# A change to a kernel

A Trainium2 kernel in raw Bass for eight cores. Each change is traced through the code before it is run; then its result is given, and at the end why.

## The inputs

From the reference program:

~~~python
kernel_name = 'mk_recurrent_d1_jaxref_1024_6fef3e'
def setup_inputs(seed: int = 0):
    np.random.seed(seed)
    _w = jnp.asarray
    def _L0_attn_setup():
        import jax, jax.numpy as jnp
        import numpy as np
        DIM = 1024
        NUM_HEADS = 16
        HEAD_DIM = DIM // NUM_HEADS
        EPS = 1e-06
        def _apply_rope(q, k):
            B, N, H, D = q.shape
            half = D // 2
            freqs = 1.0 / 10000 ** (jnp.arange(0, half, dtype=jnp.float32) / half)
            t = jnp.arange(N, dtype=jnp.float32)
            freqs = jnp.outer(t, freqs)
            emb = jnp.concatenate([freqs, freqs], axis=-1)
            cos = jnp.cos(emb)[None, :, None, :]
            sin = jnp.sin(emb)[None, :, None, :]
            def rot(x):
                x1, x2 = (x[..., :half], x[..., half:])
                return jnp.concatenate([-x2, x1], axis=-1)
            return (q * cos + rot(q) * sin, k * cos + rot(k) * sin)
        def _rmsnorm(x, scale):
            var = jnp.mean(jnp.square(x.astype(jnp.float32)), axis=-1, keepdims=True)
            return (x * jax.lax.rsqrt(var + EPS) * scale).astype(x.dtype)
        key = jax.random.key(seed)
        ks = jax.random.split(key, 6)
        B, N = (4, 2048)
        x = jax.random.normal(ks[0], (B, N, DIM), dtype=jnp.float32)
        lim_qkv = float(np.sqrt(6.0 / (DIM + 3 * DIM)))
        w_qkv = jax.random.uniform(ks[1], (DIM, 3 * DIM), jnp.float32, -lim_qkv, lim_qkv)
        q_scale = jnp.ones((HEAD_DIM,), jnp.float32)
        k_scale = jnp.ones((HEAD_DIM,), jnp.float32)
        lim_p = float(np.sqrt(6.0 / (DIM + DIM)))
        w_proj = jax.random.uniform(ks[2], (DIM, DIM), jnp.float32, -lim_p, lim_p)
        b_proj = jnp.zeros((DIM,), jnp.float32)
        return {'x': x, 'w_qkv': w_qkv, 'q_scale': q_scale, 'k_scale': k_scale, 'w_proj': w_proj, 'b_proj': b_proj}
    _L0_attn_in = _L0_attn_setup()
    def _L0_ffn_setup():
        import jax, jax.numpy as jnp
        import numpy as np
        DIM = 1024
        HIDDEN = 3072
        SCALE = 1.0 / 127.0
        def _dequant(w_int, dtype):
            return w_int.astype(dtype) * jnp.asarray(SCALE, dtype)
        key = jax.random.key(seed)
        k_x, k_g, k_u, k_d = jax.random.split(key, 4)
        x = jax.random.normal(k_x, (4, 2048, DIM), dtype=jnp.float32)
        w_gate = jax.random.randint(k_g, (HIDDEN, DIM), -127, 128, dtype=jnp.int32)
        w_up = jax.random.randint(k_u, (HIDDEN, DIM), -127, 128, dtype=jnp.int32)
        w_down = jax.random.randint(k_d, (DIM, HIDDEN), -127, 128, dtype=jnp.int32)
        return {'x': x, 'w_gate': w_gate, 'w_up': w_up, 'w_down': w_down}
    _L0_ffn_in = _L0_ffn_setup()
    _d = {
        "L0_attn_x": _L0_attn_in["x"],
        "L0_attn_w_qkv": _L0_attn_in["w_qkv"],
        "L0_attn_q_scale": _L0_attn_in["q_scale"],
        "L0_attn_k_scale": _L0_attn_in["k_scale"],
        "L0_attn_w_proj": _L0_attn_in["w_proj"],
        "L0_attn_b_proj": _L0_attn_in["b_proj"],
        "L0_ffn_w_gate": _L0_ffn_in["w_gate"],
        "L0_ffn_w_up": _L0_ffn_in["w_up"],
        "L0_ffn_w_down": _L0_ffn_in["w_down"],
    }
    _x0 = _d["L0_attn_x"]
    _d["L0_attn_x"] = jax.random.normal(jax.random.fold_in(jax.random.key(seed), 1), (4, 8192, 1024), dtype=_x0.dtype)
    del _x0
    return _d
~~~

## The kernel

This version passes the check below. Parts that the changes do not touch are left out, as marked.

~~~python
import numpy as np
import concourse.bass as bass
import concourse.mybir as mybir
from concourse.bass_utils import run_bass_kernel_spmd
F32 = mybir.dt.float32
BF16 = mybir.dt.bfloat16
I32 = mybir.dt.int32
AF = mybir.ActivationFunctionType
ALU = mybir.AluOpType
AXX = mybir.AxisListType.X
D = 1024
HD = 64
HID = 3072
NTOT = 8192
NOWN = 4096
TT = 512
NT = NTOT // TT
NTO = NOWN // TT
NC = D // 128
NPAIR = 8
NPG = 4
NQT = NTO
NCH = NTOT // 128
# ... lines 24 to 31 stand in the diff
        self.sem = sem
        self.n = 0
    def up(self, ins):
        ins.then_inc(self.sem, 1)
        self.n += 1
# ... lines 37 to 53 stand in the diff
    def add_load(self, pg, t):
        self.loads.append((pg, t))
        return len(self.loads) - 1
    def add_job(self, pg, t, kind, s):
# ... lines 58 to 65 stand in the diff
            j = self.add_job(0, t, 1, s)
            prep += [("h", j, 0), ("h", j, 1)]
        for pg in range(1, NPG):
            for t in range(NT):
# ... lines 70 to 73 left out
                if t < NTO:
                    q = self.add_job(pg, t, 1, s)
                    prep += [("h", q, 0), ("h", q, 1)]
                prep.append(("v", vn, 1, s))
# ... lines 78 to 150 stand in the diff
                self.last_of_load[self.jobs[s[1]][3]] = s
            elif s[0] == "v":
                self.last_of_load[s[3]] = s
        self.last_job_of_load, self.job_no = {}, {}
        for j, (pg, t, kind, s) in enumerate(self.jobs):
# ... lines 156 to 175 stand in the diff
                if s[2]:
                    post(i + 1, ("ra", s[1]), ("rb", s[1]), ("rc", s[1]), ("rd", s[1]))
# ... lines 178 to 180 left out
                post(i + 6, ("re", s[1], 0), ("re", s[1], 1))
            elif s[0] == "v" and s[2]:
                self.pool[i + 1].append(("vs", s[1]))
            elif s[0] == "g" and s[1] % 2:
                self.act[i + 2].append(("th", s[1] // 2))
                post(i + 4, ("ww", s[1] // 2))
            elif s[0] == "d" and s[2] == 2:
                self.act[i + 2].append(("ty", s[1]))
                post(i + 4, ("gy", s[1]))
            elif s[0] == "o":
                post(i + 1, ("ox", s[1], s[2]))
        cost = {"nz": 0.85, "na": 0.7, "zr": 0.85, "no": 0.7, "ra": 1.35, "rb": 0.7, "rc": 1.35,
                "rd": 0.7, "re": 0.7, "ww": 1.25, "gy": 0.7, "ox": 0.7}
# ... lines 194 to 207 stand in the diff
                self.dve[i].append(s)
# ... lines 209 to 215 left out
                elif s[0] == "ox":
# ... lines 217 to 223 stand in the diff
            e = seen[("ev",) + s]
            if s[0] == "u":
# ... lines 226 to 235 stand in the diff
                assert seen[("no", Q)] < seen[("ev", "pv", 4 * Q + 8)]
        self.loads_on_sync()
    def loads_on_sync(self):
        sy = self.sync
# ... lines 240 to 244 left out
        for P in range(NPAIR):
# ... lines 246 to 253 left out
            if P:
# ... lines 255 to 263 stand in the diff
            wave[self.at[("u", NHC * (ft - 1) - 1)] + 1].append(("xn", ft))
        for n in range(NHC * NTO):
            wave[f0 - 6 if n < 4 else self.at[("g", n - 4)] + 1].append(("wg", n))
# ... lines 267 to 273 stand in the diff
        for qt in range(NQT):
            Q = NQT * (NPAIR - 1) + qt
# ... lines 276 to 286 left out
def build_program():
# ... lines 288 to 309 left out
    plan = Plan()
    jobs, loads = plan.jobs, plan.loads
    from contextlib import ExitStack
    with ExitStack() as es:
        E = es.enter_context
        def sb(name, cols, dt):
            return E(nc.sbuf_tensor(name, [128, cols], dt))
        onesD = sb("onesD", 128, BF16)
        bones = sb("bones", 128, BF16)
        onesz = sb("onesz", 32, BF16)
# ... lines 320 to 333 left out
        vb = sb("vb", NTOT, BF16)
# ... lines 335 to 338 left out
        def at(byte, cols, dt=BF16):
            n = cols if dt == BF16 else 2 * cols
            o = byte // 2
            assert o + n <= PH
            sl = ph[:, o:o + n]
            return sl if dt == BF16 else sl.bitcast(dt)
        def three(ap, n):
            return ap.rearrange("p (c n) -> p c n", n=n)
        w = [three(at(0, 6144), 768), three(at(12288, 6144), 768)]
# ... lines 348 to 371 stand in the diff
        wp = at(0, NC * D)
        ob = [three(at(24576, 4096), TT), three(at(32768, 4096), TT)]
# ... lines 374 to 385 left out
        pf = [E(nc.psum_tensor("pf0", [128, 512], F32)), E(nc.psum_tensor("pf1", [128, 512], F32))]
        def sbank(k):
            return psc[:, 512 * k:512 * (k + 1)]
        def sem(name):
            return E(nc.semaphore(name))
        def sems(name, n):
            return [sem("%s%d" % (name, k)) for k in range(n)]
        s_con, s_wp, s_x0 = sem("s_con"), sem("s_wp"), sems("s_x0", 4)
        s_xf, s_cs, s_w, s_xp = sems("s_xf", 3), sems("s_cs", 3), sems("s_w", 2), sems("s_xp", 2)
        s_k, s_v, s_q = sems("s_k", 4), sems("s_v", 4), sems("s_q", 8)
        s_xn, s_wg, s_wu, s_wd = sems("s_xn", 2), sems("s_wg", 4), sems("s_wu", 4), sems("s_wd", 2)
        s_ob, s_ox = sems("s_ob", 2), sems("s_ox", 2)
# ... lines 398 to 400 left out
        p_s1, p_s2, p_h, p_b, p_v = (sem(x) for x in ("p_s1", "p_s2", "p_h", "p_b", "p_v"))
        p_s, p_f, p_o = (sem(x) for x in ("p_s", "p_f", "p_o"))
        a_c, a_m, a_ms, a_rstd, a_xb, a_xsq, a_raw, a_sq, a_v, a_rk, a_ln = (
            sem(x) for x in ("a_c", "a_m", "a_ms", "a_rstd", "a_xb", "a_xsq", "a_raw", "a_sq",
                             "a_v", "a_rk", "a_ln"))
        a_exp, a_th, a_ty = (sem(x) for x in ("a_exp", "a_th", "a_ty"))
        v_c, v_con, v_var, v_b, v_ln, v_ro, v_ks = (
            sem(x) for x in ("v_c", "v_con", "v_var", "v_b", "v_ln", "v_ro", "v_ks"))
        v_f, v_o, v_nz, v_ww, v_gy, v_ox, v_ot, q_sq = (
            sem(x) for x in ("v_f", "v_o", "v_nz", "v_ww", "v_gy", "v_ox", "v_ot", "q_sq"))
        NPJ = NT + 1
        def ev(s):
            return plan.event[s] + 1
        def slot(g):
            return ring[:, (g % RING) * 1024:(g % RING) * 1024 + 1024]
# ... lines 416 to 427 left out
        def _(sy):
# ... lines 429 to 499 left out
            sy.wait_ge(p_s2, NT)
# ... lines 501 to 507 stand in the diff
                        if n < NT + 2:
                            sy.wait_ge(p_v, 2 * (n - 1))
                            sy.wait_ge(p_h, 2 * NPJ)
                        else:
                            sy.wait_ge(p_f, ev(plan.last_of_load[n - 2]))
# ... lines 513 to 601 left out
        def _(gp):
# ... lines 603 to 605 left out
            def squares(j, f):
                gp.wait_ge(v_f, ev(("h", j, f)))
                if j - 2 >= NPJ:
                    gp.wait_ge(p_f, ev(("b", j - 2)))
                else:
                    gp.wait_ge(p_b, min(j - 1, NPJ))
                gp.tensor_tensor(out=sq[j % 2][f][:, :], in0=raw[j % 2][f][:, :],
# ... lines 613 to 619 stand in the diff
                        if pg == 2:
                            gp.wait_ge(p_f, ev(plan.last_of_load[NT + NTO - 2]))
                        elif pg == 3:
                            gp.wait_ge(p_f, ev(plan.last_of_load[NT + NTO - 2 + NT]))
# ... lines 624 to 651 left out
                    elif s[0] == "os":
                        Q = s[1]
# ... lines 654 to 657 left out
                    elif s[0] == "gs":
                        ft, dd = divmod(s[1], NC)
                        gp.wait_ge(v_gy, s[1] + 1)
                        gp.dma_start(out=g_scr[ft][:, dd, :], in_=gst[:, :]).then_inc(g_g, 16)
                    elif s[0] == "xs":
                        _, qt, oo = s
                        k = NC * qt + oo
                        gp.wait_ge(v_ot, k + 1)
                        gp.dma_start(out=out_fm[oo * 128:(oo + 1) * 128, qt * TT:(qt + 1) * TT],
# ... lines 667 to 695 stand in the diff
                    te.wait_ge(a_xb, u + 1)
# ... lines 697 to 709 left out
                if u >= 2:
# ... lines 711 to 717 stand in the diff
                    if t == 0:
                        te.wait_ge(s_w[0], 16)
                    for n, j in enumerate(plan.pre_jobs[t]):
                        for f in range(2):
# ... lines 722 to 733 stand in the diff
                if c == 0:
                    te.wait_ge(s_q[qt], 64 * (P + 1))
                if qt == 0 and c % 16 == 0:
                    te.wait_ge(s_k[c // 16], 64 * (P + 1))
# ... lines 738 to 746 left out
            def pv(g):
                Q, c = divmod(g, NCH)
                P, qt = divmod(Q, NQT)
                first, last = g % 16 == 0, g % 16 == 15
                if first:
                    te.wait_ge(v_f, plan.before[("pv", g // 16)])
                    if qt == 0:
                        te.wait_ge(s_v[c // 16], 16 * (P + 1))
                te.wait_ge(a_exp, g + 1)
                pr = slot(g)
                out = pf[plan.bank[("pv", g // 16)]]
                te.matmul(out[0:64, :], vb[:, c * 128:c * 128 + 64], pr[:, 0:512],
                          start=first, stop=last, tile_position=(0, 0))
                i = te.matmul(out[64:128, :], vb[:, c * 128 + 64:(c + 1) * 128],
# ... lines 761 to 817 stand in the diff
            te.wait_ge(a_raw, 2 * NPJ)
            te.wait_ge(a_v, 2 * NT)
# ... lines 820 to 837 stand in the diff
            te.wait_ge(a_exp, NU)
            te.wait_ge(s_wp, 16)
            te.wait_ge(s_ob[qt % 2], 16 * (qt // 2 + 1))
            for oo in range(NC):
                if oo == 6:
                    te.wait_ge(v_f, ev(("pv", NB - 1)))
                elif oo == 7:
                    te.wait_ge(v_f, ev(("z", NB - 1)))
                for dd in range(NPAIR - 1):
                    te.matmul(outs[oo], wp[:, dd * D + oo * 128:dd * D + (oo + 1) * 128],
                              ob[qt % 2][:, dd, :], start=dd == 0, stop=False)
            te.wait_ge(v_o, NPAIR * NQT)
            dd = NPAIR - 1
# ... lines 851 to 855 left out
        def _(sc):
# ... lines 857 to 878 left out
            for u in range(NT + 2):
# ... lines 880 to 901 left out
                if u >= 2:
                    for j in plan.pre_jobs[u - 2]:
                        sc.wait_ge(p_b, j + 1)
                        if j:
                            sc.wait_ge(a_rk, j)
# ... lines 907 to 915 stand in the diff
                    for n, j in enumerate(plan.pre_jobs[t]):
                        for f in range(2):
                            sc.wait_ge(p_h, 2 * j + f + 1)
# ... lines 919 to 925 left out
                        if n == 0:
                            for f in range(2):
# ... lines 928 to 930 left out
                                sc.activation(
                                    out=vst[:, :, 2 * f:2 * f + 2, :],
                                    in_=sbank(4 + f).rearrange("p (c q d) -> p q c d", c=2, q=2),
# ... lines 934 to 940 stand in the diff
                    sc.wait_ge(p_s, g + 1)
                    if g >= RING and (g - RING) % 16 == 0:
                        sc.wait_ge(p_f, ev(("z", (g - RING) // 16)))
                    b = 2 * (g % 3)
                    sc.activation(out=slot(g), in_=psc[:, 512 * b:512 * b + 1024], func=AF.Exp,
                                  bias=cbias[:, 0:1], scale=1.0).then_inc(a_exp, 1)
                for s in plan.act[i]:
                    if s[0] == "lk":
# ... lines 949 to 960 stand in the diff
                        if not ffn:
                            ffn = True
                            sc.preload_act_table_set("exp_and_others")
                            sc.wait_ge(v_ks, len(jobs))
# ... lines 965 to 971 stand in the diff
                        sc.wait_ge(v_f, ev(("d", m, 2)))
# ... lines 973 to 977 left out
        def _(ve):
# ... lines 979 to 1008 left out
            def rope(j, step):
# ... lines 1010 to 1013 left out
                if step == 0:
# ... lines 1015 to 1017 left out
                    else:
# ... lines 1019 to 1026 stand in the diff
                        out=mm[1][:, :], in0=r1[:, :], scalar=s1, in1=si, op0=ALU.mult,
# ... lines 1028 to 1034 stand in the diff
                                                    in1=c, op0=ALU.mult, op1=ALU.mult))
                    read["m3"] = tick.up(ve.scalar_tensor_tensor(
                        out=mm[3][:, :], in0=r0[:, :], scalar=s0, in1=si, op0=ALU.mult,
# ... lines 1038 to 1044 stand in the diff
                    ve.wait_ge(a_rk, j + 1)
                    ve.wait_ge(v_ro, j + 1)
# ... lines 1047 to 1056 stand in the diff
                if u < NT:
                    ve.wait_ge(p_s2, u + 1)
                    ve.wait_ge(a_ms, u + 1)
                    ve.scalar_tensor_tensor(out=vrow, in0=sbank(1), scalar=1.0 / D, in1=vrow,
                                            op0=ALU.mult, op1=ALU.subtract).then_inc(v_var, 1)
# ... lines 1062 to 1108 left out
            def evict(s):
# ... lines 1110 to 1117 left out
                elif s[0] == "v":
                    _, vn, f, _ = s
                    stored_v(ve, vn)
                    ve.tensor_copy(out=vst[:, :, 2 * f:2 * f + 2, :],
# ... lines 1122 to 1129 stand in the diff
                    if n == 0:
                        ve.wait_ge(v_ks, len(jobs))
# ... lines 1132 to 1140 stand in the diff
                    n = s[1]
                    ve.wait_ge(v_ww, n // 2 + 1)
                    ft, hh = divmod(n, NHC)
# ... lines 1144 to 1179 left out
            def stage(s):
# ... lines 1181 to 1203 left out
                elif s[0] == "no":
                    Q = s[1]
# ... lines 1206 to 1215 left out
                elif s[0] == "ww":
                    n = s[1]
                    ve.wait_ge(a_th, n + 1)
# ... lines 1219 to 1225 stand in the diff
                    ve.wait_ge(a_ty, m + 1)
# ... lines 1227 to 1231 left out
                elif s[0] == "ox":
# ... lines 1233 to 1239 stand in the diff
            for s in (("nz", Q, 0), ("nz", Q, 1), ("na", Q), ("zr", Q, 0), ("zr", Q, 1),
                      ("zr", Q, 2), ("zr", Q, 3), ("no", Q)):
                stage(s)
            outs = [sbank(k) for k in range(6)]
            outs += [pf[plan.bank[(x, NB - 1)]][:, :] for x in ("pv", "z")]
            for oo in range(NC):
                k = NC * (NQT - 1) + oo
                ve.wait_ge(p_o, oo + 1)
                product(k, NQT - 1, oo, outs[oo]).then_inc(v_ox, 1)
                ve.wait_ge(v_ox, oo + 1)
                residual(k, NQT - 1, oo)
    return nc
def _rope_tables(npos):
    half = 32
# ... lines 1254 to 1277 left out
    for pg in range(NPG):
# ... lines 1279 to 1312 left out
        in_maps.append(dict(x_t=np.ascontiguousarray(xt), wq_t=wq_t, wp_t=wp_t,
                            b_projt=b_projt, scl4=scl4, sclr=sclr, wg_t=wg_t, wu_t=wu_t,
                            wd_t=wd_t, cs_t=np.ascontiguousarray(c_c)))
# ... lines 1316 to 1322 left out
~~~

## The check

Each version is built for the chip and then run in the instruction-level simulator with its race detector on. The run must end, and the outputs must be finite and agree with the reference within bounds. A version can fail by a data race, a semaphore race, a deadlock, NaN or inf, wrong values, a read of memory that it has not written, or a refusal by the build. The simulator fills memory that was never written with NaN and refuses most reads of bytes that still belong to an earlier tile.

## Change 1, to the kernel above

~~~diff
--- before.py
+++ after.py
@@ -24,8 +24,10 @@
 NU = NPAIR * NQT * NCH
 NB = NU // 16
 NI = NB * 8
+NL = NI + 8
 RING = 24
 NHC = HID // 128
+NFG = NTO * (2 * NHC + 3 * NC)
 Q127 = float(1.0 / 127.0)
 class Tick:
     def __init__(self, sem):
@@ -37,17 +39,17 @@
         return self.n
     def hold(self, eng):
         eng.wait_ge(self.sem, self.n)
-SLOT = (1, 3, 6, 7)
-PVS = {0: (0, 6), 2: (6, 11), 4: (11, 16)}
+LAG = 6
 class Plan:
     def __init__(self):
         self.jobs = [(0, 0, 0, 0), (0, 0, 1, 0)] + [(0, t, 0, t) for t in range(1, NT)]
         self.loads = [(0, t) for t in range(NT)]
         self.pre_jobs = [[0, 1]] + [[t + 1] for t in range(1, NT)]
-        self.dve = [[] for _ in range(NI + 2)]
-        self.act = [[] for _ in range(NI + 2)]
-        self.pool = [[] for _ in range(NI + 4)]
-        self.sync = [[] for _ in range(NI + 4)]
+        self.pe = [[] for _ in range(NL)]
+        self.dve = [[] for _ in range(NL)]
+        self.act = [[] for _ in range(NL)]
+        self.pool = [[] for _ in range(NL + 2)]
+        self.sync = [[] for _ in range(NL + 2)]
         self.fill()
         self.number()
         self.place()
@@ -58,8 +60,6 @@
         self.jobs.append((pg, t, kind, s))
         return len(self.jobs) - 1
     def fill(self):
-        slots = [2, 3] + [8 * v + 4 + r for v in range(NB) for r in SLOT]
-        slots = [i for i in slots if i < NI + 2]
         prep = []
         for t in range(1, NTO):
             s = self.add_load(0, t)
@@ -78,73 +78,82 @@
         ffn = []
         for ft in range(NTO):
             n0 = NHC * ft
-            ffn += [("g", n0), ("g", n0 + 1)]
+            ffn += [("g", n0 + n) for n in range(4)]
             for n in range(0, NHC, 2):
-                if n + 2 < NHC:
-                    ffn += [("g", n0 + n + 2), ("g", n0 + n + 3)]
+                if n + 4 < NHC:
+                    ffn += [("g", n0 + n + 4), ("g", n0 + n + 5)]
                 ffn += [("u", n0 + n), ("u", n0 + n + 1)]
             for m in range(NC * ft, NC * (ft + 1)):
                 ffn += [("d", m, 0), ("d", m, 1), ("d", m, 2)]
+        outs = {}
+        for qt in range(NQT - 1):
+            w0 = 4 * (NQT * (NPAIR - 1) + qt) + 5
+            per = 2 if qt < NQT - 2 else 3
+            for oo in range(NC):
+                outs.setdefault(w0 + oo // per, []).append(("o", qt, oo))
+        end = 4 * NQT * (NPAIR - 1) + 3
         self.at = {}
-        self.group_at = {}
         due = []
-        def put(i, s):
-            self.at[s] = i
-            self.group_at.setdefault(i, []).append(s)
-        i, todo = 0, list(prep)
-        while todo or due:
-            v, j = divmod(i - 4, 8)
-            ready = [x for x in due if x[0] <= i]
-            if i in slots and todo:
-                s = todo[0]
-                if not (s[0] == "h" and s[1] >= NT + 3 and
-                        self.at.get(("b", s[1] - 2), NI) > i - (4 if s[2] == 0 else 6)):
-                    todo.pop(0)
-                    put(i, s)
+        start = None
+        for v in range(-1, NB):
+            mine = []
+            while prep and len(mine) < 4 and sum(x[0] == "h" for x in mine + prep[:1]) < 4:
+                mine.append(prep.pop(0))
+            if not prep and not mine and not due and start is None:
+                start = v + 1
+            if start is not None and start <= v < end:
+                done = (v - start) * NFG // (end - start)
+                mine = ffn[done:(v + 1 - start) * NFG // (end - start)]
+            mine += outs.get(v, [])
+            self.part(v, mine, due)
+    def part(self, v, groups, due):
+        i0 = 8 * v + LAG
+        steps = []
+        if v >= 0:
+            steps = [(("pv", v), k, 16) for k in range(16)] + [(("z", v), k, 8) for k in range(8)]
+        for s in groups:
+            steps += [(s, k, 8) for k in range(8)]
+        total, k = len(steps), 0
+        for r in range(8):
+            i = i0 + r
+            upto = total * (r + 1) // 8
+            if v < 0:
+                upto = 0 if r < 4 else total * (r - 3) // 4
+            elif r < 4:
+                upto = max(upto, 6 * (r + 1))
+            else:
+                upto = max(upto, 24 + (total - 24) * (r - 3) // 4 if total < 48 else upto)
+            while k < upto:
+                s, n, of = steps[k]
+                self.pe[i].append((s, n))
+                if n == of - 1:
+                    self.at[s] = i
                     if s[0] == "h" and s[2]:
                         due.append((i + 3, ("b", s[1])))
-            if j in (5, 7) and v >= 0 and ready:
-                put(i, due.pop(0)[1])
-            i += 1
-        start = i + 8
-        out0 = 8 * (4 * ((NPAIR - 1) * NQT + 1) + 1) + 4
-        free = [x for x in slots if start <= x < out0 - 16]
-        assert len(free) >= len(ffn), (len(free), len(ffn))
-        for n, s in enumerate(ffn):
-            put(free[n * len(free) // len(ffn)], s)
-        for qt in range(NQT - 1):
-            first = 8 * (4 * ((NPAIR - 1) * NQT + qt + 1) + 1) + 4
-            free = [x for x in slots if x >= first and x not in self.group_at]
-            for oo in range(NC):
-                put(free[oo], ("o", qt, oo))
+                k += 1
+            if v >= 0 and due and due[0][0] <= i:
+                s = due.pop(0)[1]
+                self.pe[i] += [(s, 0), (s, 1)]
+                self.at[s] = i
     def number(self):
+        steps = {"pv": 16, "b": 2}
         self.event, self.bank, self.before = {}, {}, {}
-        last = [0, 0]
-        left = [-2, -1]
+        last, left = [0, 0], [-2, -1]
         held = None
-        n = 0
-        for i in range(NI + 2):
-            v, j = divmod(i - 4, 8)
-            if j == 0 and v >= 0:
-                held = 0 if left[0] < left[1] else 1
-                self.bank[("pv", v)] = held
-                self.before[("pv", v)] = last[held]
-            todo = list(self.group_at.get(i, []))
-            if j == 4 and v >= 0:
-                todo.insert(0, ("pv", v))
-            elif j == 5 and v >= 0:
-                todo.insert(0, ("z", v))
-            for s in todo:
-                self.event[s] = len(self.event)
-                if s[0] == "pv":
-                    b, held = held, None
-                else:
+        for i in range(NL):
+            for s, k in self.pe[i]:
+                if k == 0:
                     b = 1 - held if held is not None else (0 if left[0] < left[1] else 1)
-                    self.bank[s] = b
-                    self.before[s] = last[b]
-                last[b] = len(self.event)
-                left[b] = n
-                n += 1
+                    self.bank[s], self.before[s] = b, last[b]
+                    if s[0] != "b":
+                        held = b
+                if k == steps.get(s[0], 8) - 1:
+                    b = self.bank[s]
+                    left[b] = len(self.event)
+                    self.event[s] = len(self.event)
+                    last[b] = len(self.event)
+                    if s[0] != "b":
+                        held = None
         self.last_of_load = {}
         for s in self.event:
             if s[0] == "h":
@@ -156,20 +165,16 @@
             self.job_no[(pg, t, kind)] = j
             self.last_job_of_load[s] = j
     def place(self):
-        ready = [[] for _ in range(NI + 12)]
+        ready = [[] for _ in range(NL + 12)]
         def post(i, *items):
-            ready[min(i, NI + 1)].extend(items)
+            ready[min(i, NL - 1)].extend(items)
         for s in self.event:
-            if s[0] == "pv":
-                i = 8 * s[1] + 8
-            elif s[0] == "z":
-                i = 8 * s[1] + 9
+            i = self.at[s]
+            if s[0] == "z":
                 if s[1] % 4 == 3 and s[1] < NB - 1:
                     Q = s[1] // 4
                     post(i + 1, ("nz", Q, 0), ("nz", Q, 1), ("na", Q), ("zr", Q, 0),
                          ("zr", Q, 1), ("zr", Q, 2), ("zr", Q, 3), ("no", Q))
-            else:
-                i = self.at[s]
             self.dve[i].append(("ev",) + s)
             if s[0] == "h":
                 self.pool[i + 1].append(("sq", s[1], s[2]))
@@ -194,14 +199,14 @@
         queue, later = [], []
         self.done = {}
         room = 0.0
-        for i in range(NI + 2):
+        for i in range(NL):
             queue += [s for s in ready[i] if s[0] not in ("zr", "no")]
             later += [s for s in ready[i] if s[0] in ("zr", "no")]
             room = 2.1 + min(0.0, room) - 0.75 * len(self.dve[i])
             while queue or later:
                 first = queue or later
                 c = cost[first[0][0]]
-                if room < 0.5 * c and i <= NI:
+                if room < 0.5 * c and i < NL - 1:
                     break
                 s = first.pop(0)
                 room -= c
@@ -217,7 +222,7 @@
                     self.pool[i + 1].append(("xs", s[1], s[2]))
         assert not queue and not later
         seen = {}
-        for i in range(NI + 2):
+        for i in range(NL):
             for k, s in enumerate(self.dve[i]):
                 seen[s] = (i, k)
         for s in self.at:
@@ -226,10 +231,12 @@
                 assert seen[("ww", s[1] // 2)] < e
             elif s[0] == "h" and s[1] >= NT + 3:
                 assert seen[("rd", s[1] - 2)] < e
-            elif s[0] == "b" and s[1] >= NT + 3:
-                assert seen[("re", s[1] - 2, 1)] < seen[("ra", s[1])]
-            elif s[0] == "g" and s[1] >= 4:
-                assert seen[("ww", s[1] // 2 - 2)] < e
+            elif s[0] == "b":
+                if s[1] >= NT + 4:
+                    assert seen[("re", s[1] - 3, 1)] < seen[("ra", s[1])]
+                assert seen[("rd", s[1])] < seen[("re", s[1], 0)]
+            elif s[0] == "g" and s[1] >= 6:
+                assert seen[("ww", s[1] // 2 - 3)] < e
         for Q in range(NPAIR * NQT - 1):
             assert seen[("na", Q)] < seen[("ev", "z", 4 * Q + 4)]
             if Q < NPAIR * NQT - 2:
@@ -255,9 +262,9 @@
                 for c4 in range(4):
                     g = NCH * (NQT * P - 1) + 16 * c4 + 15
                     sy[g // 2 + 1].append(("kb", P, c4))
-                    sy[8 * (g // 16) + 9].append(("vb", P, c4))
+                    sy[self.at[("pv", g // 16)] + 1].append(("vb", P, c4))
         f0 = self.at[("g", 0)]
-        wave = [[] for _ in range(NI + 4)]
+        wave = [[] for _ in range(NL + 2)]
         wave[f0 - 6] += [("xn", 0)]
         wave[f0 + 4] += [("xn", 1)]
         for ft in range(2, NTO):
@@ -267,7 +274,7 @@
             wave[f0 - 6 if n < 4 else self.at[("u", n - 4)] + 1].append(("wu", n))
         for m in range(NC * NTO):
             wave[f0 + 8 if m < 2 else self.at[("d", m - 2, 2)] + 1].append(("wd", m))
-        for i in range(NI + 4):
+        for i in range(NL + 2):
             sy[i] += wave[i]
         end = self.at[("d", NC * NTO - 1, 2)]
         sy[self.at[("u", NHC * NTO - 1)] + 1].append(("wp",))
@@ -348,24 +355,25 @@
         xp = [three(at(24576, 4096), TT), three(at(32768, 4096), TT)]
         cs = [at(40960 + 4096 * k, 1024, F32) for k in range(3)]
         mm = [at(53248 + 2048 * k, TT, F32) for k in range(4)]
-        oo_ = [[at(61440 + 4096 * k + 2048 * f, TT, F32) for f in range(2)] for k in range(2)]
+        oo_ = [[at((61440, 65536, 96256)[k] + 2048 * f, TT, F32) for f in range(2)]
+               for k in range(3)]
         raw = [[at(69632 + 4096 * k + 2048 * f, TT, F32) for f in range(2)] for k in range(2)]
         sq = [[at(77824 + 2048 * k + 1024 * f, TT) for f in range(2)] for k in range(2)]
-        ssum = at(81920, TT, F32)
-        lnk = at(83968, TT, F32)
-        rstdk = at(86016, TT, F32)
-        kst = three(at(88064, 2 * TT), TT)
-        vst = at(90112, 2 * TT).rearrange("p (q c d) -> p q c d", q=2, c=4)
+        ssum = [at(81920 + 2048 * k, TT, F32) for k in range(2)]
+        rstdk = [at(86016 + 2048 * k, TT, F32) for k in range(2)]
+        lnk = at(90112, TT, F32)
+        kst = three(at(92160, 2 * TT), TT)
+        vst = at(94208, 2 * TT).rearrange("p (q c d) -> p q c d", q=2, c=4)
         xnf = [three(at(0, 4096), TT), three(at(24576, 4096), TT)]
         wgb = [at(8192 + 2048 * k, D) for k in range(4)]
         wub = [at(16384 + 2048 * k, D) for k in range(4)]
-        wdb = [at(32768, HID), at(38912 + 45056, HID)]
+        wdb = [at(32768, HID), at(38912 + 49152, HID)]
         h0 = 38912
         hb = [at(h0 + 1024 * k, TT) for k in range(NHC)]
-        gc = [at(h0 + 24576 + 4096 * k, 2 * TT, F32) for k in range(2)]
-        th = at(h0 + 32768, 2 * TT, F32)
-        ww = [at(h0 + 36864 + 4096 * k, 2 * TT, F32) for k in range(2)]
-        y0 = h0 + 45056 + 6144
+        gc = [at(h0 + 24576 + 4096 * k, 2 * TT, F32) for k in range(3)]
+        th = at(h0 + 36864, 2 * TT, F32)
+        ww = [at(h0 + 40960 + 4096 * k, 2 * TT, F32) for k in range(2)]
+        y0 = h0 + 49152 + 6144
         yb = [at(y0, TT, F32), at(y0 + 2048, TT, F32)]
         ty = at(y0 + 4096, TT, F32)
         gst = at(y0 + 6144, TT)
@@ -501,7 +509,7 @@
             stored_v(sy, NT)
             for c4 in range(4):
                 load_v(0, c4)
-            for i in range(NI + 4):
+            for i in range(NL + 2):
                 for s in plan.sync[i]:
                     if s[0] == "xp":
                         n = s[1]
@@ -613,7 +621,7 @@
                                  in1=raw[j % 2][f][:, :], op=ALU.mult).then_inc(q_sq, 1)
             gp.wait_ge(s_x0[3], 16)
             load_w(0)
-            for i in range(NI + 4):
+            for i in range(NL + 2):
                 for s in plan.pool[i]:
                     if s[0] == "wq":
                         pg = s[1]
@@ -667,29 +675,26 @@
                                      in_=ou[k % 2][:, :]).then_inc(g_out[k % 2], 16)
         @block.tensor
         def _(te):
-            def halves(j, f, out, ready):
+            def halves(j, f, out, c):
                 pg, t, kind, s = jobs[j]
                 o = 256 * kind + 128 * f
-                for c in range(NC):
-                    i = te.matmul(out, w[pg % 2][:, c, o:o + 128], xp[s % 2][:, c, :],
-                                  start=c == 0, stop=c == NC - 1)
-                i.then_inc(ready, 1)
-            def sums(j, out, ready):
-                if j < NPJ:
-                    te.wait_ge(a_sq, 2 * (j + 1))
-                else:
-                    te.wait_ge(q_sq, 2 * (j + 1 - NPJ))
-                te.matmul(out, bones[:, :], sq[j % 2][0][:, :], start=True, stop=False)
-                te.matmul(out, bones[:, :], sq[j % 2][1][:, :], start=False, stop=True
-                          ).then_inc(ready, 1)
-            def values(pg, s, half, out, ready):
-                for tc in range(2):
-                    k = 2 * half + tc
-                    for c in range(NC):
-                        i = te.matmul(out[:, 256 * tc:256 * (tc + 1)],
-                                      xp[s % 2][:, c, 128 * k:128 * (k + 1)],
-                                      w[pg % 2][:, c, 512:768], start=c == 0, stop=c == NC - 1)
-                i.then_inc(ready, 1)
+                return te.matmul(out, w[pg % 2][:, c, o:o + 128], xp[s % 2][:, c, :],
+                                 start=c == 0, stop=c == NC - 1)
+            def sums(j, out, k):
+                if k == 0:
+                    if j < NPJ:
+                        te.wait_ge(a_sq, 2 * (j + 1))
+                    else:
+                        te.wait_ge(q_sq, 2 * (j + 1 - NPJ))
+                return te.matmul(out, bones[:, :], sq[j % 2][k][:, :], start=k == 0, stop=k == 1)
+            def values(pg, s, half, out, k):
+                tc, c0 = divmod(2 * k, NC)
+                r = 2 * half + tc
+                for c in (c0, c0 + 1):
+                    i = te.matmul(out[:, 256 * tc:256 * (tc + 1)],
+                                  xp[s % 2][:, c, 128 * r:128 * (r + 1)],
+                                  w[pg % 2][:, c, 512:768], start=c == 0, stop=c == NC - 1)
+                return i
             te.wait_ge(v_con, 1)
             for u in range(NT + 2):
                 if u < NT:
@@ -711,7 +716,8 @@
                     for j in plan.pre_jobs[u - 2]:
                         if j:
                             te.wait_ge(a_ln, j)
-                        sums(j, pf[0][:, :], p_b)
+                        sums(j, pf[0][:, :], 0)
+                        sums(j, pf[0][:, :], 1).then_inc(p_b, 1)
                 if 1 <= u <= NT:
                     t = u - 1
                     te.wait_ge(v_ln, u)
@@ -722,12 +728,16 @@
                             if j:
                                 te.wait_ge(a_raw, 2 * (j - 1) + f + 1)
                                 te.wait_ge(a_sq, 2 * (j - 1) + f + 1)
-                            halves(j, f, sbank(2 + f), p_h)
+                            for c in range(NC):
+                                k = halves(j, f, sbank(2 + f), c)
+                            k.then_inc(p_h, 1)
                         if n == 0:
                             for f in range(2):
                                 if t:
                                     te.wait_ge(a_v, 2 * (t - 1) + f + 1)
-                                values(0, t, f, sbank(4 + f), p_v)
+                                for c in range(NC):
+                                    k = values(0, t, f, sbank(4 + f), c)
+                                k.then_inc(p_v, 1)
             def scores(g):
                 Q, c = divmod(g, NCH)
                 P, qt = divmod(Q, NQT)
@@ -761,57 +771,58 @@
                               pr[:, 512:1024], start=first, stop=last, tile_position=(0, 64))
                 if last:
                     i.then_inc(p_f, 1)
-            def zsum(v):
-                te.wait_ge(v_f, plan.before[("z", v)])
+            def zsum(v, k):
+                if k == 0:
+                    te.wait_ge(v_f, plan.before[("z", v)])
+                    te.wait_ge(a_exp, 16 * v + 16)
                 out = pf[plan.bank[("z", v)]]
-                for k in range(8):
-                    pr = [slot(16 * v + 2 * k), slot(16 * v + 2 * k + 1)]
-                    for q in range(4):
-                        hh, odd = divmod(q, 2)
-                        i = te.matmul(out[32 * q:32 * (q + 1), :], onesz[:, :],
-                                      pr[odd][:, 512 * hh:512 * (hh + 1)], start=k == 0,
-                                      stop=k == 7, tile_position=(0, 32 * q))
-                i.then_inc(p_f, 1)
-            def group(s):
-                te.wait_ge(v_f, plan.before[s])
+                pr = [slot(16 * v + 2 * k), slot(16 * v + 2 * k + 1)]
+                for q in range(4):
+                    hh, odd = divmod(q, 2)
+                    i = te.matmul(out[32 * q:32 * (q + 1), :], onesz[:, :],
+                                  pr[odd][:, 512 * hh:512 * (hh + 1)], start=k == 0,
+                                  stop=k == 7, tile_position=(0, 32 * q))
+                if k == 7:
+                    i.then_inc(p_f, 1)
+            def group(s, k):
                 out = pf[plan.bank[s]][:, :]
+                last = k == 7
+                if k == 0:
+                    te.wait_ge(v_f, plan.before[s])
                 if s[0] in ("h", "v"):
                     pg, t, kind, n = jobs[s[1]] if s[0] == "h" else (s[1] // NT, 0, 0, s[3])
-                    te.wait_ge(s_xp[n % 2], 16 * ((n - NT) // 2 + 1))
-                    te.wait_ge(s_w[pg % 2], 16 * (pg // 2 + 1))
-                    if s[0] == "h":
-                        halves(s[1], s[2], out, p_f)
-                    else:
-                        values(pg, n, s[2], out, p_f)
+                    if k == 0:
+                        te.wait_ge(s_xp[n % 2], 16 * ((n - NT) // 2 + 1))
+                        te.wait_ge(s_w[pg % 2], 16 * (pg // 2 + 1))
+                    i = halves(s[1], s[2], out, k) if s[0] == "h" else values(pg, n, s[2], out, k)
                 elif s[0] == "b":
-                    sums(s[1], out, p_f)
+                    i = sums(s[1], out, k)
+                    last = k == 1
                 elif s[0] in ("g", "u"):
                     n = s[1]
                     ft = n // NHC
                     wt, sw = (wgb, s_wg) if s[0] == "g" else (wub, s_wu)
-                    te.wait_ge(s_xn[ft % 2], 16 * (ft // 2 + 1))
-                    te.wait_ge(sw[n % 4], 16 * (n // 4 + 1))
-                    for c in range(NC):
-                        i = te.matmul(out, wt[n % 4][:, c * 128:(c + 1) * 128],
-                                      xnf[ft % 2][:, c, :], start=c == 0, stop=c == NC - 1)
-                    i.then_inc(p_f, 1)
+                    if k == 0:
+                        te.wait_ge(s_xn[ft % 2], 16 * (ft // 2 + 1))
+                        te.wait_ge(sw[n % 4], 16 * (n // 4 + 1))
+                    i = te.matmul(out, wt[n % 4][:, k * 128:(k + 1) * 128], xnf[ft % 2][:, k, :],
+                                  start=k == 0, stop=last)
                 elif s[0] == "d":
                     _, m, part = s
-                    te.wait_ge(s_wd[m % 2], 16 * (m // 2 + 1))
-                    te.wait_ge(v_f, ev(("u", NHC * (m // NC) + 8 * part + 7)))
-                    for k in range(8):
-                        hh = 8 * part + k
-                        i = te.matmul(out, wdb[m % 2][:, hh * 128:(hh + 1) * 128],
-                                      hb[hh][:, :], start=k == 0, stop=k == 7)
-                    i.then_inc(p_f, 1)
+                    hh = 8 * part + k
+                    if k == 0:
+                        te.wait_ge(s_wd[m % 2], 16 * (m // 2 + 1))
+                        te.wait_ge(v_f, ev(("u", NHC * (m // NC) + 8 * part + 7)))
+                    i = te.matmul(out, wdb[m % 2][:, hh * 128:(hh + 1) * 128], hb[hh][:, :],
+                                  start=k == 0, stop=last)
                 elif s[0] == "o":
                     _, qt, oo = s
-                    te.wait_ge(s_wp, 16)
-                    te.wait_ge(s_ob[qt % 2], 16 * (qt // 2 + 1))
-                    for dd in range(NPAIR):
-                        i = te.matmul(out,
-                                      wp[:, dd * D + oo * 128:dd * D + (oo + 1) * 128],
-                                      ob[qt % 2][:, dd, :], start=dd == 0, stop=dd == NPAIR - 1)
+                    if k == 0:
+                        te.wait_ge(s_wp, 16)
+                        te.wait_ge(s_ob[qt % 2], 16 * (qt // 2 + 1))
+                    i = te.matmul(out, wp[:, k * D + oo * 128:k * D + (oo + 1) * 128],
+                                  ob[qt % 2][:, k, :], start=k == 0, stop=last)
+                if last:
                     i.then_inc(p_f, 1)
             te.wait_ge(a_ms, NT)
             te.wait_ge(v_var, NT)
@@ -820,18 +831,17 @@
             scores(0)
             scores(1)
             te.wait_ge(a_ln, NPJ)
-            for i in range(NI + 2):
+            for i in range(NL):
                 for g in (2 * i + 2, 2 * i + 3):
                     if g < NU:
                         scores(g)
-                v, j = divmod(i - 4, 8)
-                if j in PVS and v >= 0:
-                    for k in range(*PVS[j]):
-                        pv(16 * v + k)
-                elif j == 5 and v >= 0:
-                    zsum(v)
-                for s in plan.group_at.get(i, ()):
-                    group(s)
+                for s, k in plan.pe[i]:
+                    if s[0] == "pv":
+                        pv(16 * s[1] + k)
+                    elif s[0] == "z":
+                        zsum(s[1], k)
+                    else:
+                        group(s, k)
             qt = NQT - 1
             outs = [sbank(k) for k in range(6)]
             outs += [pf[plan.bank[(x, NB - 1)]][:, :] for x in ("pv", "z")]
@@ -907,9 +917,9 @@
                         sc.activation(out=lnk[:, :], in_=pf[0][:, :], func=AF.Ln,
                                       bias=eps6[:, 0:1], scale=1.0 / HD).then_inc(a_ln, 1)
                         sc.wait_ge(a_ln, j + 1)
-                        if j:
-                            sc.wait_ge(v_ks, j)
-                        sc.activation(out=rstdk[:, :], in_=lnk[:, :], func=AF.Exp, scale=-0.5
+                        if j > 1:
+                            sc.wait_ge(v_ks, j - 1)
+                        sc.activation(out=rstdk[j % 2][:, :], in_=lnk[:, :], func=AF.Exp, scale=-0.5
                                       ).then_inc(a_rk, 1)
                 if 1 <= u <= NT:
                     t = u - 1
@@ -934,7 +944,7 @@
                                     func=AF.Copy).then_inc(a_v, 1)
             sc.wait_ge(v_ln, NT)
             ffn = False
-            for i in range(NI + 2):
+            for i in range(NL):
                 for g in (2 * i, 2 * i + 1):
                     if g >= NU:
                         break
@@ -949,12 +959,12 @@
                         j = s[1]
                         sc.wait_ge(v_f, ev(("b", j)))
                         sc.wait_ge(a_rk, j)
-                        sc.activation(out=lnk[:, :], in_=ssum[:, :], func=AF.Ln).then_inc(a_ln, 1)
+                        sc.activation(out=lnk[:, :], in_=ssum[j % 2][:, :], func=AF.Ln).then_inc(a_ln, 1)
                     elif s[0] == "rk":
                         j = s[1]
                         sc.wait_ge(a_ln, j + 1)
-                        sc.wait_ge(v_ks, j)
-                        sc.activation(out=rstdk[:, :], in_=lnk[:, :], func=AF.Exp, scale=-0.5
+                        sc.wait_ge(v_ks, j - 1)
+                        sc.activation(out=rstdk[j % 2][:, :], in_=lnk[:, :], func=AF.Exp, scale=-0.5
                                       ).then_inc(a_rk, 1)
                     elif s[0] == "th":
                         n = s[1]
@@ -965,7 +975,7 @@
                         sc.wait_ge(v_f, ev(("g", 2 * n + 1)))
                         if n:
                             sc.wait_ge(v_ww, n)
-                        sc.activation(out=th[:, :], in_=gc[n % 2][:, :], func=AF.Tanh
+                        sc.activation(out=th[:, :], in_=gc[n % 3][:, :], func=AF.Tanh
                                       ).then_inc(a_th, 1)
                     elif s[0] == "ty":
                         m = s[1]
@@ -1019,8 +1029,8 @@
                         ve.wait_ge(v_f, ev(("h", j, 1)))
                     if j:
                         ve.wait_ge(v_ro, j)
-                    if j > 1:
-                        ve.wait_ge(v_ks, j - 1)
+                    if j > 2:
+                        ve.wait_ge(v_ks, j - 2)
                     tick.up(ve.scalar_tensor_tensor(out=mm[0][:, :], in0=r0[:, :], scalar=s0,
                                                     in1=c, op0=ALU.mult, op1=ALU.mult))
                     read["m1"] = tick.up(ve.scalar_tensor_tensor(
@@ -1028,7 +1038,7 @@
                         op1=ALU.mult))
                 elif step == 1:
                     ve.wait_ge(v_c, read["m1"])
-                    tick.up(ve.tensor_tensor(out=oo_[j % 2][0][:, :], in0=mm[0][:, :],
+                    tick.up(ve.tensor_tensor(out=oo_[j % 3][0][:, :], in0=mm[0][:, :],
                                              in1=mm[1][:, :], op=ALU.subtract))
                 elif step == 2:
                     tick.up(ve.scalar_tensor_tensor(out=mm[2][:, :], in0=r1[:, :], scalar=s1,
@@ -1038,7 +1048,7 @@
                         op1=ALU.mult))
                 else:
                     ve.wait_ge(v_c, read["m3"])
-                    ve.tensor_tensor(out=oo_[j % 2][1][:, :], in0=mm[2][:, :], in1=mm[3][:, :],
+                    ve.tensor_tensor(out=oo_[j % 3][1][:, :], in0=mm[2][:, :], in1=mm[3][:, :],
                                      op=ALU.add).then_inc(v_ro, 1)
             def rms(j, half):
                 if half == 0:
@@ -1047,10 +1057,10 @@
                     if j:
                         stored(ve, j)
                     read["k0"] = tick.up(ve.tensor_tensor(
-                        out=kst[:, 0, :], in0=oo_[j % 2][0][:, :], in1=rstdk[:, :], op=ALU.mult))
+                        out=kst[:, 0, :], in0=oo_[j % 3][0][:, :], in1=rstdk[j % 2][:, :], op=ALU.mult))
                 else:
                     ve.wait_ge(v_c, read["k0"])
-                    ve.tensor_tensor(out=kst[:, 1, :], in0=oo_[j % 2][1][:, :], in1=rstdk[:, :],
+                    ve.tensor_tensor(out=kst[:, 1, :], in0=oo_[j % 3][1][:, :], in1=rstdk[j % 2][:, :],
                                      op=ALU.mult).then_inc(v_ks, 1)
             for u in range(NT + 2):
                 todo = plan.pre_jobs[u - 2] if u >= 2 else []
@@ -1122,8 +1132,8 @@
                                    in_=ps.rearrange("p (c q d) -> p q c d", c=2, q=2)
                                    ).then_inc(v_f, 1)
                 elif s[0] == "b":
-                    ve.wait_ge(a_ln, s[1])
-                    ve.tensor_scalar(out=ssum[:, :], in0=ps, scalar1=1.0 / HD, scalar2=1e-6,
+                    ve.wait_ge(a_ln, s[1] - 1)
+                    ve.tensor_scalar(out=ssum[s[1] % 2][:, :], in0=ps, scalar1=1.0 / HD, scalar2=1e-6,
                                      op0=ALU.mult, op1=ALU.add).then_inc(v_f, 1)
                 elif s[0] == "g":
                     n = s[1]
@@ -1132,9 +1142,9 @@
                         stored(ve, len(jobs))
                         stored_v(ve, NT * NPG)
                         ve.wait_ge(a_rk, len(jobs))
-                    if n >= 4:
-                        ve.wait_ge(v_ww, n // 2 - 1)
-                    ve.tensor_scalar(out=gc[n // 2 % 2][:, n % 2 * TT:(n % 2 + 1) * TT], in0=ps,
+                    if n >= 6:
+                        ve.wait_ge(v_ww, n // 2 - 2)
+                    ve.tensor_scalar(out=gc[n // 2 % 3][:, n % 2 * TT:(n % 2 + 1) * TT], in0=ps,
                                      scalar1=0.5 * Q127, scalar2=None, op0=ALU.mult
                                      ).then_inc(v_f, 1)
                 elif s[0] == "u":
@@ -1219,7 +1229,7 @@
                     if n >= 2:
                         ve.wait_ge(v_f, ev(("u", 2 * n - 3)))
                     ve.scalar_tensor_tensor(out=ww[n % 2][:, :], in0=th[:, :], scalar=1.0,
-                                            in1=gc[n % 2][:, :], op0=ALU.add, op1=ALU.mult
+                                            in1=gc[n % 3][:, :], op0=ALU.add, op1=ALU.mult
                                             ).then_inc(v_ww, 1)
                 elif s[0] == "gy":
                     m = s[1]
@@ -1233,7 +1243,7 @@
                     _, qt, oo = s
                     ve.wait_ge(v_f, ev(("o", qt, oo)))
                     residual(NC * qt + oo, qt, oo)
-            for i in range(NI + 2):
+            for i in range(NL):
                 for s in plan.dve[i]:
                     stage(s)
             Q = NPAIR * NQT - 1
~~~

### Trace

1. Hunks in diff order.
- Constants: `NL = NI + 8`, `NFG`. `SLOT`/`PVS` go, and `LAG = 6` comes.
- Plan: `self.pe` lists single matmul steps per slot. `fill`/`part` spread pv, z and groups over eight slots, and the FFN order runs four g ahead of u instead of two.
- `number`: banks and events come from walking `pe`. `place`: slots come from `self.at`. The asserts change.
- Sync: vb loads follow `self.at[("pv", ..)]`, and lists grow.
- Memory: `oo_` 3 deep, `ssum` and `rstdk` 2 deep, `gc` 3 deep; `th`, `ww`, `wdb[1]`, `y0` move.
- TensorE: `halves`, `sums`, `values`, `zsum`, `group` take a step k.
- ScalarE, VectorE: new indices, and waits `v_ks`, `a_ln`, `v_ww` loosened by one.

2. Constants: NQT=8, NCH=64, NU=4096, NB=256, NI=2048, NL=2056. The last `part` has v=255, i0=2046, last slot 2053, inside NL. For v=-1, i0=-2 and `upto = 0 if r < 4`, so first use is slot 2.

3. Does the layout overlap? `oo_`: 61440..65536, 65536..69632, then `raw` at 69632; third at 96256..100352. `ssum` 81920..86016, `rstdk` ..90112, `lnk` ..92160, `kst` ..94208, `vst` ..96256. FFN: `hb` 38912..63488, `gc` ..75776, `th` ..79872, `ww` ..88064, `wdb[1]` ..94208, and `y0` = 94208. All are disjoint within a phase. PH is in left-out lines; the FFN layout's growth is 4 KiB, so the total cannot be formed here.

4. Are the k-step matmuls complete? `values`: `divmod(2 * k, NC)` gives k=0 → tc 0, c 0,1; k=3 → c 6,7; k=4 → tc 1, c 0,1; k=7 → c 6,7. The second start clears bits over a finished half only; the Trainium skill says the data stays. `halves` and `sums` carry correct start/stop. Each increment sits on the last matmul, and the skill states matmuls complete in order.

5. Can an interleaved b share the bank of an open group? `b = 1 - held if held is not None`, and b leaves `held` alone, so it takes the other bank. `before` is the last event of that bank. Event numbers follow last steps, and `self.dve[i].append(("ev",) + s)` follows event order. Closed.

6. Loosened attention waits. `ssum[j % 2]` is written after `a_ln` ≥ j-1, so Ln(j-2) is done. `rstdk[j % 2]` is written after `v_ks` ≥ j-1, so rms(j-2) is done. `oo_[j % 3]` is written after `v_ks` ≥ j-2, so rms(j-3) is done. Each names the previous user of its buffer.

7. Ring: exp of g=24+16v falls in ACT slot 8v+12 and waits z(v). With `upto = max(upto, 6 * (r + 1))`, z(v) ends by r=3, slot 8v+9. z starts no earlier than slot 8v+8, while exp 16v+15 is in ACT slot 8v+7. No cycle.

8. FFN order. `ffn` begins g0 g1 g2 g3, g4 g5 u0 u1, g6 g7 u2 u3. So g pair n now precedes u pair n-2. Formerly the order was g2 g3 u0 u1 g4 g5, with u1 ahead of g5. The `ww` stage keeps `if n >= 2: ve.wait_ge(v_f, ev(("u", 2 * n - 3)))`. For n=2 that is u1, now issued after g5. `v_f` for u1 comes from VectorE's own eviction of u1. Question: can ww(2) be placed in `self.dve` ahead of ("ev","u",1)? If so, VectorE waits on itself.

9. Where FFN starts. Prep: 14 h first, then per pg the t groups; lines 70 to 73 are left out, and two h of kind 0 are taken there, as `prep.append(("v", ...))` and `q` suggest. At most three h and four groups go in a block: v=-1..2 take 12, v=3 takes h h k0. Then 20 blocks per pg (12 for t<8, 8 for the rest) end at v=63. At v=64 the last b is still in `due`, so v=65 sets start=66. end = 4·8·7+3 = 227, length 161, NFG = 576. Cumulative cuts: 576/161→3, 1152/161→7, 1728/161→10. So v=66: g0 g1 g2; v=67: g3 g4 g5 u0; v=68: u1 g6 g7.

10. Slots. v=67: total 56, `upto` 7,14,21,28,35,42,49,56; g5 is steps 40..47, done at r=6, slot 536+6+6=548. `post(i + 4, ("ww", 2))` gives 552. v=68: total 48, `upto` 6,12,18,24,30,36,..; u1 is steps 24..31, done at r=5, slot 544+6+5=555. So ev u1 stands in `dve[555]`.

11. Could the queue push ww(2) past 555? z(67) ends at slot 545 and posts its eight items at 546.
- 546 (ev g3): room 1.35, nz, nz → -0.35.
- 547 (ev g4): room 1.0, na → 0.3.
- 548 (ev g5): room 1.35, zr, zr → -0.35.
- 549 (ev u0): room 1.0, zr → 0.15.
- 550 (no ev): room 2.1, ww(1) then zr → 0.
- 551: no(16) → 1.4.
- 552 (ev pv 68): room 1.35, ww(2) costs 1.25, placed.

ww(2) is thus three slots ahead of ev u1.

12. Do asserts catch it? For u: `assert seen[("ww", s[1] // 2)] < e`, ww(0) before ev u0: 544 against 549, holds. For g: `assert seen[("ww", s[1] // 2 - 3)] < e` starts at g6, ww(0), holds. Nothing printed asserts ev u(2n-3) before ww(n).

13. At run time VectorE reaches ww(2) in slot 552 and waits for `v_f` ≥ ev(u1). All printed `v_f` increments belong to evictions, in event order, one each; those before slot 552 stop short of u1, as its own eviction is in VectorE's later program. The wait cannot be met. VectorE stops, TensorE stalls on `before`, and the rest follow.

14. Does the phase estimate matter? Other cuts meet it too: g(2n+1) last in a block v ends at 8v+13, ww posts at 8v+17, and u(2n-3) ends at 8v+19 or later, past the next pv and z. Block sizes 3 and 4 sweep through these phases for 161 blocks, so a small shift in start only moves the first stall.

15. Weighing. Layout, banks, attention rotations and ring waits close. The FFN lookahead grew to four g while `ww` has two buffers and its wait still names u(2n-3); VectorE then waits for its own later eviction, on every schedule. A PH refusal is possible but unseen. Forecast: the kernel should hang when the feed-forward part begins.

Verdict before the run: it deadlocks (chance of passing: 5 in 100).

### Result

The version deadlocked.

~~~text
DeadlockException: Deadlock detected!
simulate(): machine quiescent with 5 timeline(s) still parked — deadlock:
  Core 0: DVE waits for an instruction of its own.
  Core 0: DVE is stuck at I-63155 (EventSemaphore, just before kernel.py:1231): v_f (Sem192) is 477 and must be >= 479. DVE I-63159 (TensorCopy, kernel.py:1185) would add 1, but comes 4 instructions after this wait, on the same engine; 999 more instructions would add to it.
  Core 0: PL is stuck at I-3033 (EventSemaphore, just before kernel.py:664): v_o (Sem193) is 17 and must be >= 18. DVE I-63250 (TensorTensor, kernel.py:1220) would add 1, but comes 95 instructions after I-63155, where DVE is stuck; 46 more instructions would add to it.
  Core 0: PE is stuck at I-17728 (EventSemaphore, just before kernel.py:808): v_f (Sem192) is 477 and must be >= 478. DVE I-63159 (TensorCopy, kernel.py:1185) would add 1, but comes 4 instructions after I-63155, where DVE is stuck; 999 more instructions would add to it.
  Core 0: SP is stuck at I-835 (EventSemaphore, just before kernel.py:560): p_f (Sem169) is 479 and must be >= 480. PE I-17744 (Matmult, kernel.py:808) would add 1, but comes 16 instructions after I-17728, where PE is stuck; 997 more instructions would add to it.
  Core 0: ACT is stuck at I-52597 (EventSemaphore, just before kernel.py:955): p_s (Sem168) is 1114 and must be >= 1115. PE I-17737 (Matmult, kernel.py:754) would add 1, but comes 9 instructions after I-17728, where PE is stuck; 2981 more instructions would add to it.
~~~

## Trying a fix

Steps 8 to 13 found it: DVE's wait for `v_f` 479 is ww(2)'s wait for u1, evicted later. `place` must post ww(n) no earlier than u(2n-3); no memory is needed. Likewise block 255's two `o` groups reuse both `pf` banks, but the tail waits only for pv and z.

~~~diff
--- before.py
+++ after.py
@@ -188,6 +188,8 @@
                 self.pool[i + 1].append(("vs", s[1]))
             elif s[0] == "g" and s[1] % 2:
-                self.act[i + 2].append(("th", s[1] // 2))
-                post(i + 4, ("ww", s[1] // 2))
+                n = s[1] // 2
+                self.act[i + 2].append(("th", n))
+                free = self.at[("u", 2 * n - 3)] if n >= 2 else i
+                post(max(i + 4, free), ("ww", n))
             elif s[0] == "d" and s[2] == 2:
                 self.act[i + 2].append(("ty", s[1]))
@@ -850,8 +852,6 @@
             te.wait_ge(s_ob[qt % 2], 16 * (qt // 2 + 1))
             for oo in range(NC):
-                if oo == 6:
-                    te.wait_ge(v_f, ev(("pv", NB - 1)))
-                elif oo == 7:
-                    te.wait_ge(v_f, ev(("z", NB - 1)))
+                if oo >= 6:
+                    te.wait_ge(v_f, ev(("o", NQT - 2, oo)))
                 for dd in range(NPAIR - 1):
                     te.matmul(outs[oo], wp[:, dd * D + oo * 128:dd * D + (oo + 1) * 128],
~~~

Evictions enter `self.dve[i]` before queued stages, so posting at u(2n-3)'s slot puts its eviction first, and the two `ww` buffers suffice. The tail now waits for the last users of both banks. The risk is ACT: th(n+1) waits for ww(n), and a ww pushed behind a later eviction could close a cycle through `psc`. Two groups usually separate them, so a pass is likelier than not. Chance of passing: 72 in 100.

The patched version passed the check.

The run confirms that the patched version ends with right values in the simulator; it was not run on a chip. The patch cures the fault: ww(n) stands after the eviction that it awaits. It gives up some of ww's early placement; the four-group lookahead stays. No run tested the tail hunk alone, so it is not proven. `place` could also assert that ww(n) follows u(2n-3)'s eviction, and that th(n+1) does not precede ww(n).

## Why change 1 failed

The deciding rule comes from the code and the message: an in-order stream cannot wait for its own later increment. In the earlier kernel u1 stood ahead of g4 and g5, so the slot of g(2n+1) alone already placed ww(n) late enough. A chip should hang too (not run): the Trainium skill calls VectorE's queue strict FIFO.

The trace in hindsight. The forecast was right, and steps 8 to 13 decided it. TensorE stopped in slot 555: `p_s` 1114 is that slot's last score. `v_o` 17 confirms step 11's no(16).

Step 9 rested on left-out lines for the group order. The count now confirms its start at block 66: 69 pv, 69 z, 333 projection groups and sums, g0 to g5 and u0 make 478 events before u1.

Step 15 is false in "banks ... close". For qt 6, `w0` is 253 and `per` 3, so block 255 runs o6 and o7 after z, in the banks of pv and z. The failing version's tail waits name `ev(("pv", NB - 1))` and `ev(("z", NB - 1))`, which do not cover those evictions. The patched version waits for them; the likely race itself was never run. Step 15 also goes too far in "on every schedule": where g(2n+1) and u(2n-3) fall in one block, u(2n-3) ends two slots after g(2n+1), and ww(n), posted four slots after g(2n+1), follows its eviction. The fault needs a block boundary between them, as between g5 and u1 here.

PH remains unprinted, but the build reached the simulator, which settles that doubt.

To carry over. When a software pipeline's issue order gains lookahead, check each in-order engine's waits on counts that only it raises against the new order: the instruction that brings the count to the awaited value (here an eviction) must be placed earlier in that engine's list than the stage that waits for it.
